# A change to a kernel

A Trainium2 kernel in raw Bass. Each change is traced through the code before it is run; then its result is given, and at the end why.

## The inputs

From the reference program:

~~~python
kernel_name = 'mk_seq_preln_d4_jaxref_r8_d32b67'
~~~

The reference program's inputs, by name, type and shape:

~~~text
L0_attn_hidden_states: float32 [2, 1024, 128]
L0_attn_w_attn: float32 [128, 384]
L0_attn_b_attn: float32 [384]
L0_attn_w_proj: float32 [128, 128]
L0_attn_b_proj: float32 [128]
L0_ffn_w_gate: int32 [384, 128]
L0_ffn_w_up: int32 [384, 128]
L0_ffn_w_down: int32 [128, 384]
L1_attn_Wq: float32 [128, 128]
L1_attn_bq: float32 [128]
L1_attn_Wk: float32 [128, 128]
L1_attn_bk: float32 [128]
L1_attn_Wv: float32 [128, 128]
L1_attn_bv: float32 [128]
L1_ffn_base_W: float32 [128, 128]
L1_ffn_base_b: float32 [128]
L1_ffn_shared_A: float32 [16, 128]
L1_ffn_shared_B: float32 [128, 16]
L1_ffn_routed_A: float32 [6, 16, 128]
L1_ffn_routed_B: float32 [6, 128, 16]
L1_ffn_router_W: float32 [6, 128]
L1_ffn_router_b: float32 [6]
L2_attn_Wq: float32 [128, 128]
L2_attn_bq: float32 [128]
L2_attn_Wk: float32 [128, 128]
L2_attn_bk: float32 [128]
L2_attn_Wv: float32 [128, 128]
L2_attn_bv: float32 [128]
L2_attn_Wo: float32 [128, 128]
L2_attn_bo: float32 [128]
L2_ffn_gate_w: float32 [128, 8]
L2_ffn_w1: float32 [8, 128, 256]
L2_ffn_b1: float32 [8, 256]
L2_ffn_w2: float32 [8, 256, 128]
L2_ffn_b2: float32 [8, 128]
L2_ffn_ln_g: float32 [8, 128]
L2_ffn_ln_b: float32 [8, 128]
L3_attn_W_qkv: float32 [128, 3072]
L3_attn_RF: float32 [16, 64, 64]
L3_attn_W_out: float32 [1024, 128]
L3_attn_b_out: float32 [128]
L3_ffn_gate_w: float32 [8, 128]
L3_ffn_w1: float32 [8, 512, 128]
L3_ffn_w2: float32 [8, 128, 512]
L3_ffn_w3: float32 [8, 512, 128]
~~~

## The kernel

This version passes the check below. Parts that the changes do not touch are left out, as marked.

~~~python
import collections
import itertools
from contextlib import ExitStack
import numpy as np
import concourse.bass as bass
from concourse import mybir
F32 = mybir.dt.float32
BF16 = mybir.dt.bfloat16
F32R = mybir.dt.float32r
I32 = mybir.dt.int32
ALU = mybir.AluOpType
ACT = mybir.ActivationFunctionType
AX = mybir.AxisListType
P = 128
B, S, D = 2, 1024, 128
T = B * S
NT = T // P
CH = 512
NC = T // CH
TPC = CH // P
LN_EPS = 1e-5
class Part:
    def __init__(self, ready, tensor=None, vector=None, scalar=None, gpsimd=None, sync=None,
                 before_norm=None, bias=None, early=True):
        self.ready, self.before_norm, self.bias, self.early = ready, before_norm or {}, bias, early
        self.tensor, self.vector, self.scalar, self.gpsimd, self.sync = tensor, vector, scalar, gpsimd, sync
class Norm:
    def __init__(self, nc, m, k, before, biased, counted):
# ... lines 29 to 34 stand in the diff
        return NC * self.k + c + 1
    def biased_value(self, c):
        return NC * self.biased + c + 1
# ... lines 38 to 43 left out
    def loads(self, n):
        area = self.k % 2
        self.m.loads[area] += n
        return self.m.loaded[area], 16 * self.m.loads[area]
    def done(self, c):
        return NC * self.counted + c + 1
    def after(self, dve, c):
        self.statistics(dve, c)
        if c and self.early:
            self.normalise(dve, c - 1)
    def vector(self, dve):
        while self.counted_stats < NC:
            self.statistics(dve, self.counted_stats)
        while self.counted_xn < NC:
            self.normalise(dve, self.counted_xn)
    def statistics(self, dve, c):
        nc, m = self.nc, self.m
        assert c == self.counted_stats
        self.counted_stats += 1
        dve.wait_ge(*self.before.ready[c])
        for t in range(c * TPC, (c + 1) * TPC):
            last = nc.vector.bn_stats(m.stats[:, t, :], m.x[:, t, :])
        last.then_inc(m.ln_var, 1)
        dve.wait_ge(m.ln_var, 2 * self.value(c) - 1)
        for t in range(c * TPC, (c + 1) * TPC):
            last = nc.vector.bn_aggr(m.meanvar[:, t, :], m.stats[:, t, :])
        last.then_inc(m.ln_var, 1)
    def normalise(self, dve, c):
        nc, m = self.nc, self.m
        self.counted_xn += 1
        dve.wait_ge(m.ln_rstd, 2 * self.value(c))
        for t in range(c * TPC, (c + 1) * TPC):
            last = nc.vector.tensor_scalar(m.xn[:, t, :], m.x[:, t, :], m.meanvar[:, t, 0:1],
                                           m.rstd[:, t:t + 1], ALU.subtract, ALU.mult)
        last.then_inc(m.ln_xn, 1)
    def gpsimd(self, pool, bias):
        nc, m = self.nc, self.m
        if self.k == 0:
            pool.wait_ge(m.set_up, 2)
# ... lines 83 to 88 left out
        for c in range(NC):
            if self.split:
                cs = slice(c * CH, (c + 1) * CH)
                high, low = self.split
                pool.wait_ge(m.x_high_set, self.split_value(c))
                nc.gpsimd.tensor_tensor(low[:, cs], m.xnT[:, cs], high[:, cs].bitcast(F32), ALU.subtract).then_inc(m.x_low_set, 1)
            if bias is not None and not self.bias_late:
                self.add_bias(pool, bias, c)
# ... lines 97 to 114 stand in the diff
                pe.wait_ge(m.ln_xnT, self.value(n - len(self.banks)))
            for j in range(TPC):
                last = nc.tensor.transpose(m.ps[:, self.banks[n % len(self.banks)], j * P:(j + 1) * P], m.xn[:, n * TPC + j, :], m.ident[:, :])
            last.then_inc(m.ln_turned, 1)
            self.turned += 1
# ... lines 120 to 122 left out
    def copy_xnT(self, act, c):
        nc, m = self.nc, self.m
        while self.copied < min(c + 1, NC):
            n = self.copied
            act.wait_ge(m.ln_turned, self.value(n))
            nc.scalar.activation(m.xnT[:, n * CH:(n + 1) * CH], m.ps[:, self.banks[n % len(self.banks)], :], ACT.Copy).then_inc(m.ln_xnT, 1)
            if self.split:
                act.wait_ge(m.ln_xnT, self.value(n))
                nc.scalar.activation(self.split[0][:, n * CH:(n + 1) * CH], m.xnT[:, n * CH:(n + 1) * CH], ACT.Copy).then_inc(m.x_high_set, 1)
            self.copied += 1
def l0_attn(nc, m, A, sem, sb, norm):
    H, HD, PAD, GH = 16, 8, 32, 4
# ... lines 135 to 137 left out
    QC = S // CH
    SLOTS_Q, SLOTS_K = (0, 0, 0, 1, 1, 2), (0, 1, 2, 1, 0, 0)
    RUNS = [[(0, 0, 1, 3), (1, 3, 1, 2), (2, 5, 1, 1)], [(0, 0, 1, 1), (0, 4, 1, 2), (1, 1, 2, 2), (2, 2, 1, 1)]]
# ... lines 141 to 144 left out
    BUFS, RING, LAG = 3, 6, 3
# ... lines 146 to 148 left out
    log_high, log_low = (m.rounded.take(f"l0a_log_{n}", [P, S], F32R) for n in ("high", "low"))
# ... lines 150 to 152 left out
    bqk = sb("l0a_bqk", [P, 2])
    bv = sb("l0a_bv", [P, D])
    weight = sb("l0a_weight", [P, S])
    identb = sb("l0a_identb", [P, P], BF16)
    before = sb("l0a_before", [P, CH + P], BF16)
    parts = sb("l0a_parts", [P, 3, 2, 2 * CH], BF16)
    vones = sb("l0a_vones", [P, NT, H, HD + 1])
    qs = sb("l0a_qs", [P, BUFS, 2, S], BF16)
    ks = sb("l0a_ks", [P, BUFS, 2, S], BF16)
    negmax = sb("l0a_negmax", [P, 2, GH, TB])
    negrest = sb("l0a_negrest", [P, GH, TPC])
    logw = sb("l0a_logw", [P, S])
    masked = sb("l0a_masked", [P, S])
    nrest = sb("l0a_nrest", [P, GH, TB])
# ... lines 167 to 172 stand in the diff
    o = m.xn
# ... lines 174 to 180 stand in the diff
    stack_in = [sem(f"l0a_stack_in{n}") for n in range(BUFS)]
    mrows_in = [sem(f"l0a_mrows_in{n}") for n in range(BUFS)]
    a_mm, max_set, nsplit, nparts_set, n_turned, mrows_set = (sem(f"l0a_{n}") for n in ("a_mm", "max_set", "nsplit", "nparts_set", "n_turned", "mrows_set"))
# ... lines 184 to 188 left out
    GROUPS = [(qc, kt) for qc in range(QC) for kt in range(TB - 1, TPC * qc - 1, -1)]
    NG = len(GROUPS)
    LAST = [max(n for n, g in enumerate(GROUPS) if g[0] == qc) for qc in range(QC)]
# ... lines 192 to 194 left out
    def probs(g):
        i = g % RING
        return m.xnT[:, :].rearrange("p (h n) -> p h n", h=GH) if i == 0 else ring[:, i - 1, :, :]
# ... lines 198 to 262 left out
    BANK, FREED, EXPS = {}, {}, {}
    def rounds():
# ... lines 265 to 274 left out
        for what, u, n in schedule():
# ... lines 276 to 283 left out
            if what == "turn_num":
                freed[what, u, n] = (o_set, u * QC + n + 1)
        for k, job in enumerate(jobs):
# ... lines 287 to 297 stand in the diff
            sp.dma_start(before[:, at:at + P], A["L0_attn_before"][:, half, :]).then_inc(w_in, 16)
        ones = A["L0_attn_tail"][STACKED:LONG, :].unsqueeze(1).broadcast_to([LONG - STACKED, 2, S])
        for buf in range(BUFS):
            for e in range(2):
                sp.dma_start(ks[HALF * e + STACKED:HALF * e + LONG, buf, :, :], ones).then_inc(tails_in, 16)
        for c in range(NC):
            for j in range(2):
# ... lines 305 to 315 stand in the diff
            if u + 2 < UNITS:
                stack(sp, u + 2)
    def maxima(sp, u):
        sp.wait_ge(mrows_set, u + 1)
        for h in range(GH):
            rows = qs[HALF * (h % 2) + STACKED:HALF * (h % 2) + LONG, u % BUFS, h // 2, :]
            sp.dma_start(rows, mrows[3 * h:3 * h + 3, u % 2, :]).then_inc(mrows_in[u % BUFS], 16)
    def stack(sp, u):
        b, g = divmod(u, G)
        sp.wait_ge(parts_out[b], OUT)
        if u >= BUFS:
            sp.wait_ge(s_mm, 2 * HALVES * (u - BUFS + 1))
        for j, to in enumerate((qs, ks)):
            src = scratch[j].rearrange("s (r h) t -> (s r) h t", h=H)
            for e in range(2):
                first = g * GH + e
                sp.dma_start(to[HALF * e:HALF * e + STACKED, u % BUFS, :, :],
                             src[:, first:first + 3:2, b * S:(b + 1) * S]).then_inc(stack_in[u % BUFS], 16)
    STACK, OUT = 16 * 4, 16 * QC * (len(RUNS[0]) + len(RUNS[1]))
# ... lines 335 to 343 left out
        nc.gpsimd.tensor_tensor(e, e, weight[:, at:at + k].unsqueeze(1).broadcast_to([P, 2, k]), ALU.mult).then_inc(weighed, 1)
    def set_ones(pool):
# ... lines 346 to 351 stand in the diff
        nc.gpsimd.tensor_scalar(logw[:, :], logw[:, :], 1 / SCALE, None, ALU.mult).then_inc(log_steps, 1)
        nc.gpsimd.tensor_scalar(masked[:, :], weight[:, :], 0.0, -1e30, ALU.is_le, ALU.mult).then_inc(log_steps, 1)
        pool.wait_ge(log_steps, 4)
# ... lines 355 to 367 stand in the diff
                n = 2 * c + j
                if n >= 4:
                    pe.wait_ge(rest_set, n - 3)
# ... lines 371 to 374 left out
                mm = nc.tensor.matmul(m.ps[:, 4, t % TPC * P:(t % TPC + 1) * P], m.xnT[:, t * P:(t + 1) * P], w[:, 2, :], start=True, stop=True)
            mm.then_inc(v_mm, 1)
# ... lines 377 to 382 stand in the diff
            return BANK[job]
        def scores_by_query(u, n):
            kind, i, pair = PIECES[n]
            k = u * NP + n
            if n == 0:
                pe.wait_ge(stack_in[u % BUFS], STACK * (u // BUFS + 1))
            wd = piece_width(n)
            first = S - wd if kind == "far" else i * P
            for e in range(2):
# ... lines 392 to 394 left out
                nc.tensor.matmul(m.ps[:, (2 * k + e) % MAX_BANKS, 0:wd], qs[rows, u % BUFS, pair, i * P:(i + 1) * P],
                                      ks[rows, u % BUFS, pair, first:first + wd], start=True, stop=True).then_inc(a_mm, 1)
# ... lines 397 to 402 left out
        def scores_by_key(u, at):
# ... lines 404 to 406 left out
            if n == 0 and p == 0:
                pe.wait_ge(mrows_in[u % BUFS], 16 * GH * (u // BUFS + 1))
# ... lines 409 to 429 left out
        def times_v(u, n):
# ... lines 431 to 437 left out
            if kt == TB - 1:
                if u * QC + qc:
                    pe.wait_ge(num_out, u * QC + qc)
# ... lines 441 to 446 left out
        def turn_numerators(u, qc):
# ... lines 448 to 450 left out
            for j in range(TPC):
                mm = nc.tensor.transpose(m.ps[:, bank, j * P:(j + 1) * P], numT[:, k % 2, j * P:(j + 1) * P], m.ident[:, :])
# ... lines 453 to 458 left out
        for c in range(NC):
            pe.wait_ge(o_set, min(UNITS * QC, (c // QC + 1) * G * QC))
            for j in range(TPC):
                mm = nc.tensor.transpose(m.ps[:, c, j * P:(j + 1) * P], o[:, c * TPC + j, :], m.ident[:, :])
# ... lines 463 to 466 left out
                mm = nc.tensor.matmul(m.ps[:, c, j * P:(j + 1) * P], oT[:, j * P:(j + 1) * P], wo[:, :], start=True, stop=True)
            mm.then_inc(y_mm, 1)
# ... lines 469 to 483 stand in the diff
                high(n + 1)
            mid(n)
            if n + 1 == 2 * QC:
                high(n + 1)
        act.wait_ge(log_steps, 1)
        nc.scalar.activation(logw[:, :], logw[:, :], ACT.Ln).then_inc(log_steps, 1)
        nc.scalar.activation(identr, m.ident[:, :], ACT.Copy)
        act.wait_ge(log_steps, 5)
        nc.scalar.activation(log_high, logw[:, :], ACT.Copy).then_inc(log_steps, 1)
        def exp(u, at):
            n, p = at
# ... lines 495 to 500 stand in the diff
                act.wait_ge(s_mm, 2 * h + e + 1)
                nc.scalar.activation(probs(g)[:, 2 * p + e, 0:wd], m.ps[:, BANK[h, e], 0:wd], ACT.Exp, scale=SCALE).then_inc(exps, 1)
        def take_numerators(u, qc):
            k = u * QC + qc
# ... lines 505 to 507 left out
            nc.scalar.activation(numT[:, k % 2, :], m.ps[:, 7, :], ACT.Copy).then_inc(num_out, 1)
        def take_maxima(u, _):
            act.wait_ge(n_turned, u + 1)
            bank = m.ps[:, BANK["turn_max", u, 0], :].bitcast(BF16)
            nc.scalar.activation(mrows[:, u % 2, :], bank[0:GH * 3, :], ACT.Copy).then_inc(mrows_set, 1)
# ... lines 513 to 516 left out
        for c in range(NC):
# ... lines 518 to 520 left out
            nc.scalar.activation(oT, m.ps[:, c, :], ACT.Copy).then_inc(oT_set, 1)
    def vector(dve, after):
        def left_of_high(n):
            c = n // 2
            cs = slice(c % 2 * CH, (c % 2 + 1) * CH)
            dve.wait_ge(high_set, n + 1)
# ... lines 527 to 547 stand in the diff
        def maximum(u, n):
            kind, i, pair = PIECES[n]
            k = u * NP + n
# ... lines 551 to 562 left out
        def split_maxima(u, _):
# ... lines 564 to 570 left out
            nc.vector.tensor_tensor(nrest[:, :, :], mine, part(0), ALU.subtract).then_inc(nsplit, 1)
# ... lines 572 to 574 left out
            nc.vector.tensor_tensor(part(2), nrest[:, :, :], part(1), ALU.subtract).then_inc(nparts_set, 1)
        def divide(u, qc):
# ... lines 577 to 579 left out
            turned = m.ps[:, BANK["turn_num", u, qc], :].rearrange("p (t h e) -> p t h e", h=GH, e=PAD)
            r = rec[:, k % 2, :].rearrange("p (t h) -> p t h", h=GH)
            nc.vector.reciprocal(r, turned[:, :, :, HD]).then_inc(rec_set, 1)
            dve.wait_ge(rec_set, k + 1)
            t0 = b * TB + qc * TPC
            nc.vector.tensor_tensor(o[:, t0:t0 + TPC, g * GH * HD:(g + 1) * GH * HD].rearrange("p t (h e) -> p t h e", e=HD),
                                    turned[:, :, :, 0:HD], r.unsqueeze(3).broadcast_to([P, TPC, GH, HD]), ALU.mult).then_inc(o_set, 1)
# ... lines 587 to 596 left out
    m.spent += [(p_mm, 2 * NC), (high_set, 2 * NC), (rest_set, 2 * NC), (mid_set, 2 * NC), (low_set, 2 * NC), (v_mm, NC), (v_set, NC),
                (a_mm, 2 * NP * UNITS), (max_set, 2 * NP * UNITS), (nparts_set, UNITS), (n_turned, UNITS), (mrows_set, UNITS),
                (s_mm, 2 * HALVES * UNITS), (weighed, POOL_COUNT[-1]), (pv_mm, NG * UNITS), (num_out, QC * UNITS),
                (num_turned, QC * UNITS), (rec_set, QC * UNITS), (o_set, QC * UNITS), (o_turned, NC), (oT_set, NC), (y_mm, NC), (v_ones, 2),
                (cleared, 1), (nsplit, 3 * UNITS), (tails_in, 16 * 2 * BUFS), (log_steps, 7)]
# ... lines 602 to 608 stand in the diff
    SCALE = 1.0 / 127.0
    m.rounded.fresh()
    x_high, x_low = norm.split_xnT()
# ... lines 612 to 616 left out
    w_in, w_all = norm.loads(1)
# ... lines 618 to 623 left out
    def widen(act):
        act.wait_ge(w_in, w_all)
        nc.scalar.activation(w_up[:, :, :], wi[:, 0:2, :], ACT.Copy).then_inc(w_set, 1)
        nc.scalar.activation(w_down[:, :], wi[:, 2, :], ACT.Copy, scale=SCALE * SCALE).then_inc(w_set, 1)
    def tensor(pe):
        def gates(c):
            norm.wait_xnT(pe, c)
            cs = slice(c * CH, (c + 1) * CH)
            for f in range(FT):
# ... lines 633 to 635 left out
                for half in range(2):
                    out, lhsT = m.ps[:, 2 * (s % 2) + half, :], w_up[:, half, f * P:(f + 1) * P]
                    nc.tensor.matmul(out, lhsT, x_high[:, cs], start=True, stop=False)
                    nc.tensor.matmul(out, lhsT, x_low[:, cs], start=False, stop=True).then_inc(up_done, 1)
# ... lines 640 to 659 left out
    def vector(dve, after):
        def add(c):
            dve.wait_ge(down_done, c + 1)
            xs = m.x[:, c * TPC:(c + 1) * TPC, :]
            nc.vector.tensor_tensor(xs, m.ps[:, 4 + c % 2, :].rearrange("p (j d) -> p j d", d=D), xs, ALU.add).then_inc(x_done, 1)
            after(dve, c)
        for c in range(NC):
            for f in range(FT):
                s = c * FT + f
                dve.wait_ge(up_done, 2 * s + 2)
                dve.wait_ge(sg_done, s + 1)
                nc.vector.tensor_tensor(hT[:, c % 2, f, :], m.ps[:, 2 * (s % 2) + 1, :], sg[:, s % 2, :], ALU.mult).then_inc(h_done, 1)
            if c:
                add(c - 1)
        add(NC - 1)
    return Part([(x_done, norm.done(c)) for c in range(NC)], tensor=tensor, vector=vector, scalar=scalar, sync=sync,
                before_norm={"scalar": widen})
def l1_attn(nc, m, A, sem, sb, norm):
    H, HD = 16, 8
# ... lines 679 to 686 left out
    bias = sb("l1a_bias", [P, 5, D])
# ... lines 688 to 693 left out
    w_in, w_all = norm.loads(8)
# ... lines 695 to 699 left out
    def sync(sp):
# ... lines 701 to 705 left out
        sp.dma_start(bias[:, 0, :], A["L1_attn_bkv"][0:1, :].broadcast_to([P, D])).then_inc(w_in, 16)
        sp.dma_start(bias[:, 1, :], A["L1_attn_bkv"][1:2, :].broadcast_to([P, D])).then_inc(w_in, 16)
        sp.dma_start(bias[:, 4, :], A["L1_attn_bkv"][1:2, :].broadcast_to([P, D])).then_inc(w_in, 16)
    def widen(dve):
        dve.wait_ge(w_in, w_all)
# ... lines 711 to 713 left out
    def rotate(pe):
        pe.wait_ge(w_in, w_all)
# ... lines 716 to 720 left out
    def take_rotated(act):
        act.wait_ge(rot_mm, 1)
        nc.scalar.activation(w[:, 2:4, :].rearrange("p a b -> p (a b)"), m.ps[:, 0, 0:2 * P], ACT.Copy)
        nc.scalar.activation(bias[:, 2:4, :].rearrange("p a b -> p (a b)"), m.ps[:, 0, 2 * P:4 * P], ACT.Copy).then_inc(rot_set, 1)
# ... lines 725 to 739 left out
    def vector(dve, after):
        count = [0]
        def then(ins):
            ins.then_inc(step, 1)
            count[0] += 1
            dve.wait_ge(step, count[0])
        for n, t in enumerate(ORDER):
            dve.wait_ge(mm_done, n + 1)
            dst, k, b0 = (kv0[:, t, :, :], 2, 0) if t < HB else (qkv1[:, t - HB, :, :], 3, 2)
            nc.vector.tensor_tensor(dst, m.ps[:, n % 4, 0:k * D].rearrange("p (a d) -> p a d", d=D), bias[:, b0:b0 + k, :],
                                    ALU.add).then_inc(taken, 1)
        for half in range(2):
            dve.wait_ge(taken, 8 * half + 8)
            hs = slice(half * TPC, (half + 1) * TPC)
            q1, k1, v1 = (qkv1[:, hs, j, :] for j in range(3))
            k0, v0 = (kv0[:, hs, j, :] for j in range(2))
            tile = lambda a: a.rearrange("p (t d) -> p t d", d=D)
            heads = lambda a: a.rearrange("p (g e) -> p g e", e=HD)
            nc.vector.tensor_tensor(tile(prod[:, 0, :]), q1, k0, ALU.mult)
            then(nc.vector.tensor_tensor(tile(prod[:, 1, :]), q1, k1, ALU.mult))
            then(nc.vector.tensor_reduce(sc[:, :, :].rearrange("p a b -> p (a b)"),
                                         prod[:, :, :].rearrange("p a (g e) -> p (a g) e", e=HD), AX.X, ALU.add))
            then(nc.vector.tensor_tensor(mx[:, :], sc[:, 0, :], sc[:, 1, :], ALU.max))
            then(nc.vector.tensor_tensor(sc[:, :, :], sc[:, :, :], mx[:, :].unsqueeze(1).broadcast_to([P, 2, TPC * H]), ALU.subtract))
            x0 = m.x[:, hs, :]
            x1 = m.x[:, HB + half * TPC:HB + (half + 1) * TPC, :]
            nc.vector.scalar_tensor_tensor(out=x0, in0=v0, scalar=0.5, in1=x0, op0=ALU.mult, op1=ALU.add).then_inc(x_done, 1)
            after(dve, half)
            dve.wait_ge(exps, half + 1)
            then(nc.vector.scalar_tensor_tensor(out=tot[:, :], in0=ex[:, 0, :], scalar=1.0, in1=ex[:, 1, :], op0=ALU.add, op1=ALU.add))
            then(nc.vector.reciprocal(tot[:, :], tot[:, :]))
            then(nc.vector.tensor_tensor(ex[:, :, :], ex[:, :, :], tot[:, :].unsqueeze(1).broadcast_to([P, 2, TPC * H]), ALU.mult))
            weight = lambda j: ex[:, j, :].rearrange("p (t h) -> p t h", h=H).unsqueeze(3).broadcast_to([P, TPC, H, HD])
            split = lambda a: a.rearrange("p t (h e) -> p t h e", e=HD)
            part = lambda j: prod[:, j, :].rearrange("p (t h e) -> p t h e", h=H, e=HD)
            then(nc.vector.tensor_tensor(part(0), split(v0), weight(0), ALU.mult))
            then(nc.vector.tensor_tensor(part(1), split(v1), weight(1), ALU.mult))
            then(nc.vector.tensor_tensor(prod[:, 0, :], prod[:, 0, :], prod[:, 1, :], ALU.add))
            then(nc.vector.tensor_tensor(x1, x1, tile(prod[:, 0, :]), ALU.add))
            assert count[0] == STEPS * (half + 1)
        after(dve, 2)
        after(dve, 3)
    return Part([(x_done, 1), (x_done, 2), (step, STEPS), (step, 2 * STEPS)], tensor=tensor, vector=vector, scalar=scalar, sync=sync,
                before_norm={"vector": widen, "tensor": rotate, "scalar": take_rotated})
def l1_ffn(nc, m, A, sem, sb, norm):
# ... lines 785 to 797 left out
    w_in, w_all = norm.loads(4)
    filled = sem("l1f_filled")
    h_mm, step, exps = sem("l1f_h_mm"), sem("l1f_step"), sem("l1f_exps")
    h_set, turned, hT_set = sem("l1f_h_set"), sem("l1f_turned"), sem("l1f_hT_set")
# ... lines 802 to 806 left out
    def tensor(pe):
        pe.wait_ge(w_in, w_all)
# ... lines 809 to 815 left out
        for c in range(NC + 1):
            if c < NC:
# ... lines 818 to 822 left out
                mm.then_inc(turned, 1)
# ... lines 824 to 834 left out
    def scalar(act):
# ... lines 836 to 838 left out
        for c in range(NC):
            act.wait_ge(turned, c + 1)
            if c >= 2:
                act.wait_ge(y_mm, c - 1)
            nc.scalar.activation(hT[:, c % 2, :], m.ps[0:HID, 4 + c % 2, :], ACT.Copy).then_inc(hT_set, 1)
    STEP_D = 3 + RANK_STEPS
    def vector(dve, after):
        count = [0]
        def then(ins):
            ins.then_inc(step, 1)
            count[0] += 1
            dve.wait_ge(step, count[0])
        L = r.logits
        then(nc.vector.memset(L[:, :, E:EP], -3e38))
        dve.wait_ge(w_in, w_all)
        hview = lambda c: m.ps[:, c, 0:TPC * W].rearrange("p (j w) -> p j w", w=W)
        for c in range(NC):
            dve.wait_ge(h_mm, c + 1)
            ts = slice(c * TPC, (c + 1) * TPC)
            nc.vector.tensor_copy(h[:, ts, E * R:HID], hview(c)[:, :, E * R:HID])
            ins = nc.vector.tensor_tensor(L[:, ts, 0:E], hview(c)[:, :, HID:W], rb[:, :].unsqueeze(1).broadcast_to([P, TPC, E]), ALU.add)
            if c == NC - 1:
                then(ins)
        ranks(nc, then, m, r, EP)
        bc = lambda a: a.unsqueeze(2).broadcast_to([P, NT, EP])
        then(nc.vector.tensor_tensor(e_[:, :, :], L[:, :, :], bc(r.first[:, :]), ALU.subtract))
        then(nc.vector.tensor_tensor(sel_[:, :, :], r.is_first[:, :, :], r.is_second[:, :, :], ALU.add))
        assert STEP_D <= count[0], count[0]
        dve.wait_ge(exps, 1)
        then(nc.vector.tensor_reduce(z[:, :], e_[:, :, :], AX.X, ALU.add))
        then(nc.vector.reciprocal(z[:, :], z[:, :]))
        then(nc.vector.tensor_tensor(sel_[:, :, :], sel_[:, :, :], e_[:, :, :], ALU.mult))
        then(nc.vector.tensor_tensor(sel_[:, :, :], sel_[:, :, :], bc(z[:, :]), ALU.mult))
        then(nc.vector.tensor_reduce(tot[:, :], sel_[:, :, :], AX.X, ALU.add))
        then(nc.vector.tensor_scalar(tot[:, :], tot[:, :], 1e-6, None, ALU.add))
        then(nc.vector.reciprocal(tot[:, :], tot[:, :]))
        then(nc.vector.tensor_tensor(wte[:, :, :], sel_[:, :, :], bc(tot[:, :]), ALU.mult))
        for c in range(NC):
            ts = slice(c * TPC, (c + 1) * TPC)
            for j in range(TPC):
                t = c * TPC + j
                ins = nc.vector.tensor_tensor(h[:, t, 0:E * R].rearrange("p (e r) -> p e r", r=R),
                                              hview(c)[:, j, 0:E * R].rearrange("p (e r) -> p e r", r=R),
                                              wte[:, t, 0:E].unsqueeze(2).broadcast_to([P, E, R]), ALU.mult)
            ins.then_inc(h_set, 1)
        for c in range(NC):
            dve.wait_ge(y_mm, c + 1)
            dve.wait_ge(m.biased, norm.biased_value(c))
            xs = m.x[:, c * TPC:(c + 1) * TPC, :]
            nc.vector.tensor_tensor(xs, m.ps[:, 6 + c % 2, :].rearrange("p (j d) -> p j d", d=D), xs, ALU.add).then_inc(x_done, 1)
            after(dve, c)
    return Part([(x_done, norm.done(c)) for c in range(NC)], tensor=tensor, vector=vector, scalar=scalar, sync=sync, bias="L1_ffn_base_b")
def l2_attn(nc, m, A, sem, sb, norm):
    H, HD = 16, 8
    G = H // 4
    PAD = 32
# ... lines 895 to 898 left out
    bqk = sb("l2a_bqk", [P, 2])
    bv = sb("l2a_bv", [P, D])
# ... lines 901 to 916 left out
    norm.bias_late = True
    w_in, w_all = norm.loads(6)
# ... lines 919 to 925 left out
    def sync(sp):
        sp.dma_start(w[:, :, :], A["L2_attn_w"]).then_inc(w_in, 16)
        sp.dma_start(wo[:, :], A["L2_attn_wo"]).then_inc(w_in, 16)
        sp.dma_start(bqk[:, :], A["L2_attn_bqk"]).then_inc(w_in, 16)
        sp.dma_start(bv[:, :], A["L2_attn_bv"].broadcast_to([P, D])).then_inc(w_in, 16)
        sp.dma_start(causal[:, :], A["causal"]).then_inc(w_in, 16)
        sp.dma_start(hmask[:, :], A["hmask"]).then_inc(w_in, 16)
    def clear(pool):
        pool.wait_ge(w_in, w_all)
# ... lines 935 to 949 left out
    def tensor(pe):
        pe.wait_ge(w_in, w_all)
        for c in range(NC):
            norm.wait_xnT(pe, c)
            cs = slice(c * CH, (c + 1) * CH)
            for j in range(2):
# ... lines 956 to 958 left out
                nc.tensor.matmul(m.ps[:, n % 4, :], w[:, j, :], m.xnT[:, cs], start=True, stop=True).then_inc(p_mm, 1)
# ... lines 960 to 1031 left out
    def scalar(act):
        for n in range(2 * NC):
# ... lines 1034 to 1038 left out
            nc.scalar.activation(pos[:, n % 2, :], m.ps[:, n % 4, :], ACT.Relu, bias=bqk[:, n % 2:n % 2 + 1]).then_inc(expd_set, 1)
        for c in range(NC):
            act.wait_ge(k_turned, c + 1)
            nc.scalar.activation(ktok[:, c * TPC:(c + 1) * TPC, :].rearrange("p t d -> p (t d)"), m.ps[:, 5, :], ACT.Copy).then_inc(ktok_set, 1)
        def oT_copy(c):
            act.wait_ge(o_turned, c + 1)
            nc.scalar.activation(oT[:, :], m.ps[:, 6, :], ACT.Copy).then_inc(oT_set, 1)
        for t in range(NT):
# ... lines 1047 to 1049 left out
            nc.scalar.activation(numT[:, t % 2, :], m.ps[:, 4, :], ACT.Copy).then_inc(n_out, 1)
# ... lines 1051 to 1053 left out
    def vector(dve, after):
        def lower(n):
# ... lines 1056 to 1058 left out
            nc.vector.tensor_scalar(low[:, n % 2, :], m.ps[:, n % 4, :], bqk[:, n % 2:n % 2 + 1], 0.0, ALU.add, ALU.min).then_inc(lowered, 1)
        dve.wait_ge(w_in, w_all)
        nc.vector.tensor_reduce(own[:, :], hmask[:, :].rearrange("p (g j) -> p j g", j=4), AX.X, ALU.add).then_inc(own_set, 1)
        lower(0)
        for n in range(2 * NC):
            if n + 1 < 2 * NC:
                lower(n + 1)
            if n % 2:
# ... lines 1067 to 1070 left out
                nc.vector.tensor_tensor(vpad[:, ts, :, 0:HD], m.ps[:, 4, :].rearrange("p (t h e) -> p t h e", h=H, e=HD),
                                        bv[:, :].rearrange("p (h e) -> p h e", e=HD).unsqueeze(1).broadcast_to([P, TPC, H, HD]), ALU.add).then_inc(v_set, 1)
# ... lines 1073 to 1090 left out
        def divide(t):
            dve.wait_ge(n_turned, t + 1)
            turned = m.ps[:, 5, :].rearrange("p (h e) -> p h e", e=PAD)
            nc.vector.tensor_scalar(den[:, t % 2, :], turned[:, :, HD], 1e-6, None, ALU.add).then_inc(den_set, 1)
# ... lines 1095 to 1115 left out
    return Part([(x_done, norm.done(c)) for c in range(NC)], tensor=tensor, vector=vector, scalar=scalar, gpsimd=gpsimd, sync=sync,
                before_norm={"gpsimd": clear}, bias="L2_attn_bo", early=False)
def l2_ffn(nc, m, A, sem, sb, norm):
# ... lines 1119 to 1147 left out
    w_in = [sem(f"l2f_w_in{u}") for u in range(2)]
    logits, step, exps = sem("l2f_logits"), sem("l2f_step"), sem("l2f_exps")
    wte_set, turned, wteT_set, lnb_mm, lnb_added = (sem(f"l2f_{n}") for n in ("wte_set", "turned", "wteT_set", "lnb_mm", "lnb_added"))
# ... lines 1151 to 1166 left out
    def tensor(pe):
# ... lines 1168 to 1173 left out
        def up(n):
            e, c = divmod(n, NC)
            cs = slice(c * CH, (c + 1) * CH)
# ... lines 1177 to 1180 left out
            for f in range(FT):
# ... lines 1182 to 1185 left out
                nc.tensor.matmul(out, w1_low[:, e % 2, fs], x_high[:, cs], start=False, stop=True).then_inc(up_done, 1)
# ... lines 1187 to 1203 left out
        def turn_weights():
            pe.wait_ge(wte_set, 1)
            for c in range(NC):
# ... lines 1207 to 1210 left out
                mm.then_inc(turned, 1)
# ... lines 1212 to 1390 left out
def l3_attn(nc, m, A, sem, sb, norm):
# ... lines 1392 to 1416 left out
    recip, high, rest = (phik[:, n // 2, n % 2 * CH:(n % 2 + 1) * CH] for n in range(3))
    norm.banks = (7,)
    w_in, w_all = norm.loads(8)
# ... lines 1420 to 1445 left out
    def before_norm(pe):
        pe.wait_ge(w_in, w_all)
# ... lines 1448 to 1452 left out
    def tensor(pe):
# ... lines 1454 to 1482 left out
        def turn_s(b):
            pe.wait_ge(s_out, B)
# ... lines 1485 to 1530 left out
        def finish(c):
            pe.wait_ge(n_rec, N_REC * (c + 1))
            pe.wait_ge(tail_act, 2 * (c // (NC // B)) + 2)
# ... lines 1534 to 1558 left out
    def scalar(act):
        for n in range(4):
            act.wait_ge(prod, n + 1)
            nc.scalar.activation(wrf_high[:, 4 * n:4 * n + 4, :].rearrange("p a b -> p (a b)"), m.ps[:, n, :], ACT.Copy).then_inc(prod_high, 1)
    def low_products(dve):
        dve.wait_ge(w_in, w_all)
        nc.vector.tensor_copy(sel[:, :, :], sel_in).then_inc(sel_set, 1)
        for n in range(4):
            dve.wait_ge(prod_high, n + 1)
            flat = lambda a: a[:, 4 * n:4 * n + 4, :].rearrange("p a b -> p (a b)")
            nc.vector.tensor_tensor(flat(wrf_low), m.ps[:, n, :], flat(wrf_high).bitcast(F32), ALU.subtract).then_inc(prod_low, 1)
    def scalar_main(act):
# ... lines 1571 to 1589 left out
        def tail_copy(b, dst, n):
            act.wait_ge(tail_mm, n)
            nc.scalar.activation(dst.rearrange("p (a b) c -> p a (b c)", a=2), m.ps[:, 6:8, :], ACT.Copy).then_inc(tail_act, 1)
# ... lines 1593 to 1604 left out
    def vector(dve, after):
# ... lines 1606 to 1612 left out
        def reciprocals(c, step):
# ... lines 1614 to 1622 left out
            elif step == 5:
                dve.wait_ge(n_rec, done + 4)
                nc.vector.tensor_copy(high.bitcast(F32R), recip).then_inc(n_rec, 1)
                nc.vector.tensor_scalar(rest, recip, rows[:, 1:2], None, ALU.mult).then_inc(n_rec, 1)
            elif step == 6:
# ... lines 1628 to 1630 left out
                nc.vector.scalar_tensor_tensor(out=rn[:, c % 2, :], in0=high, scalar=rows[:, 0:1], in1=rest, op0=ALU.mult, op1=ALU.add).then_inc(n_rec, 1)
# ... lines 1632 to 1653 left out
    return Part([(x_done, norm.done(c)) for c in range(NC)], tensor=tensor, vector=vector, scalar=scalar_main, sync=sync,
                before_norm={"tensor": before_norm, "scalar": scalar, "vector": low_products}, bias="L3_attn_b_out")
def l3_ffn(nc, m, w_dram, gate_dram, sem, sb, sb_late, norm):
# ... lines 1657 to 1662 left out
    RING = 4
# ... lines 1664 to 1701 left out
    w_in = sem("l3f_w_in")
# ... lines 1703 to 1709 left out
    turned, xgT_set, up_done, sg_done, h_done, down_done, y_set = (m.again() for _ in range(7))
# ... lines 1711 to 1745 left out
    def gpsimd(pool):
        def gather(s):
            if s >= RING:
                pool.wait_ge(*turned(s - RING + 1))
# ... lines 1750 to 1763 left out
    def tensor(pe):
# ... lines 1765 to 1784 left out
        def turn(s):
# ... lines 1786 to 1788 left out
            nc.tensor.transpose(m.ps[:, 6 + s % 2, 0:P], xg[:, s % RING, :], m.ident[:, :]).then_inc(turned.sem, 1)
# ... lines 1790 to 1820 left out
    def scalar(act):
# ... lines 1822 to 1828 left out
        for s in range(TILES):
# ... lines 1830 to 1839 left out
            nc.scalar.activation(y[:, s % RING, :], m.ps[:, 4 + s % 2, 0:D], ACT.Copy).then_inc(y_set.sem, 1)
    TB = NX // 4
    def vector(dve, after):
# ... lines 1843 to 1851 left out
        def distances():
            nc.vector.tensor_tensor(d1[:, :, :], bc(r.first[:, :]), L[:, :, :], ALU.subtract).then_inc(shifted.sem, 1)
# ... lines 1854 to 1929 left out
        def copy_turned(s):
            dve.wait_ge(*turned(s + 1))
# ... lines 1932 to 1967 left out
    r.logits, r.is_first, r.is_second, r.tmp, r.rest = (
        sb(f"{name}_{n}", [P, NT, E]) for n in ("logits", "is_first", "is_second", "tmp", "rest"))
# ... lines 1970 to 1988 left out
BIASES = ["L0_attn_b_proj", "L1_ffn_base_b", "L2_attn_bo", "L3_attn_b_out"]
# ... lines 1990 to 1995 left out
        self.sem, self.spent = sem, spent
# ... lines 1997 to 2015 left out
def program(nc, A, out, parts):
    with ExitStack() as ctx:
        def sb(name, shape, dt=F32):
            return ctx.enter_context(nc.sbuf_tensor(name, shape, dt))
        def sem(name):
            return ctx.enter_context(nc.semaphore(name))
        m = Memory()
        m.ps = ctx.enter_context(nc.psum_tensor("ps", [P, 8, 512], F32))
# ... lines 2024 to 2029 left out
        m.ident = sb("ident", [P, P])
        m.descending = sb("descending", [P, 8])
        m.stats = sb("stats", [P, NT, 6])
        m.meanvar = sb("meanvar", [P, NT, 2])
        m.vareps = sb("vareps", [P, NT])
# ... lines 2035 to 2041 stand in the diff
        m.biased, m.x_done = sem("biased"), sem("x_done")
        m.ln_xn, m.ln_turned, m.ln_xnT = sem("ln_xn"), sem("ln_turned"), sem("ln_xnT")
# ... lines 2044 to 2047 left out
        m.bias_of = {name: m.bias[:, n, :] for n, name in enumerate(BIASES)}
# ... lines 2049 to 2052 left out
        start = Part([(m.x_in[c], 16) for c in range(NC)])
        built = []
        for k, name in enumerate(parts):
            sb = arenas[k % 2].fresh()
            norm = Norm(nc, m, k, built[-1][1] if built else start, sum(p.bias is not None for _, p in built),
                        sum(p.ready[0][0] is m.x_done for _, p in built))
# ... lines 2059 to 2076 left out
            built.append((norm, part))
        last = built[-1][1]
        following = {id(a): b for (a, _), (b, _) in zip(built, built[1:])}
        def after(norm):
            return following[id(norm)].after if id(norm) in following else lambda dve, c: None
        block = ctx.enter_context(nc.Block())
        @block.sync
        def _(sp):
# ... lines 2085 to 2091 stand in the diff
                sp.dma_start(m_bias, A[name].broadcast_to([P, D])).then_inc(m.consts_in, 16)
            for k, (norm, part) in enumerate(built):
                if k >= 2:
                    for c in range(NC):
                        sp.wait_ge(*built[k - 2][1].ready[c])
# ... lines 2097 to 2099 left out
            for c in range(NC):
                sp.wait_ge(*last.ready[c])
                sp.dma_start(out_view[:, c * TPC:(c + 1) * TPC, :], m.x[:, c * TPC:(c + 1) * TPC, :]).then_inc(m.out_written, 16)
            sp.wait_ge(m.out_written, 16 * NC)
        @block.tensor
        def _(pe):
            for norm, part in built:
                if "tensor" in part.before_norm:
                    part.before_norm["tensor"](pe)
                if part.tensor:
                    part.tensor(pe)
        @block.vector
        def _(dve):
# ... lines 2113 to 2119 stand in the diff
            for norm, part in built:
                if "scalar" in part.before_norm:
                    part.before_norm["scalar"](act)
                part.scalar(act)
        @block.gpsimd
        def _(pool):
            nc.gpsimd.memset(m.xn1[:, :, D:D + 1], 1.0).then_inc(m.set_up, 1)
            nc.gpsimd.memset(m.power[:, :], -0.5).then_inc(m.set_up, 1)
            for norm, part in built:
                if "gpsimd" in part.before_norm:
                    part.before_norm["gpsimd"](pool)
                norm.gpsimd(pool, m.bias_of.get(part.bias))
# ... lines 2132 to 2155 left out
    before = np.where(np.tril(np.ones((P, P)), -1) > 0, -1e30, 0)
# ... lines 2157 to 2212 left out
def kernel(**inputs):
# ... lines 2214 to 2217 left out
    A = {k[3:]: nc.dram_tensor(k, v.shape, mybir.dt.from_np(v.dtype), kind="ExternalInput").ap() for k, v in arrays.items()}
    A["scratch"] = nc.dram_tensor("scratch", (2, 6, P, T), BF16, kind="Internal").ap()
# ... lines 2220 to 2223 left out
~~~

## The check

Each version is built for the chip and then run in the instruction-level simulator with its race detector on. The run must end, and the outputs must be finite and agree with the reference within bounds. A version can fail by a data race, a semaphore race, a deadlock, NaN or inf, wrong values, a read of memory that it has not written, or a refusal by the build. The simulator fills memory that was never written with NaN and refuses most reads of bytes that still belong to an earlier tile.

## Change 1, to the kernel above

~~~diff
--- before.py
+++ after.py
@@ -29,6 +29,7 @@
         self.nc, self.m, self.k, self.before, self.biased, self.counted = nc, m, k, before, biased, counted
         self.early = before.early
         self.banks, self.bias_late = (6, 7), False
+        self.inside, self.turn_to = False, [min(c + 2, NC) for c in range(NC)]
         self.split, self.splits_before = None, m.splits
         self.counted_stats = self.counted_xn = self.turned = self.copied = 0
     def value(self, c):
@@ -97,18 +98,18 @@
     def add_bias(self, pool, bias, c):
         nc, m = self.nc, self.m
         if c == 0 and self.k == 0:
-            pool.wait_ge(m.consts_in, 16 * (2 + len(BIASES)))
+            pool.wait_ge(m.consts_in, 16 * (1 + len(BIASES)))
         xs = m.x[:, c * TPC:(c + 1) * TPC, :]
         pool.wait_ge(m.ln_xn, self.value(c))
         nc.gpsimd.tensor_tensor(xs, xs, bias.unsqueeze(1).broadcast_to([P, TPC, D]), ALU.add).then_inc(m.biased, 1)
     def wait_xnT(self, pe, c):
         nc, m = self.nc, self.m
-        if self.turned == 0:
+        if self.turned == 0 and self.k == 0:
+            pe.wait_ge(m.set_up, 2)
+            pe.wait_ge(m.ident_in, 16)
+        elif self.turned == 0:
             pe.wait_ge(*self.before.ready[NC - 1])
-            if self.k == 0:
-                pe.wait_ge(m.set_up, 2)
-                pe.wait_ge(m.consts_in, 16 * (2 + len(BIASES)))
-        while self.turned < min(c + 2, NC):
+        while self.turned < self.turn_to[c]:
             n = self.turned
             pe.wait_ge(m.ln_xn, self.value(n))
             if n >= len(self.banks):
@@ -167,6 +168,7 @@
     nparts = sb("l0a_nparts", [P, 2, TB, GH * 3], BF16)
     mrows = sb("l0a_mrows", [GH * 3, 2, S], BF16)
     ring = sb("l0a_ring", [P, RING - 1, GH, CH])
+    parts_of = [parts, ring[:, 2:4, :, :].rearrange("p a h n -> p (a h n)")[:, 0:6 * CH].bitcast(BF16).rearrange("p (a j n) -> p a j n", a=3, j=2)]
     numT = sb("l0a_numT", [P, 2, CH])
     rest = numT
     rec = sb("l0a_rec", [P, 2, TPC * GH])
@@ -174,7 +176,10 @@
     oT = numT[:, 0, :]
     scratch = A["scratch"]
     parts_out = [sem(f"l0a_parts_out{b}") for b in range(B)]
-    w_in, w_all = norm.loads(8)
+    first_in = sem("l0a_first_in")
+    w_in, w_all = norm.loads(5)
+    norm.inside, norm.bias_late = True, True
+    norm.turn_to = [(c // QC + 1) * QC for c in range(NC)]
     v_ones, cleared, tails_in = sem("l0a_v_ones"), sem("l0a_cleared"), sem("l0a_tails_in")
     p_mm, high_set, rest_set, mid_set, low_set = (sem(f"l0a_{n}") for n in ("p_mm", "high_set", "rest_set", "mid_set", "low_set"))
     v_mm, v_set = sem("l0a_v_mm"), sem("l0a_v_set")
@@ -287,11 +292,12 @@
             if k >= 4:
                 FREED[job] = freed[jobs[k - 4]]
     rounds()
+    def first_loads(sp):
+        sp.dma_start(w[:, :, :], A["L0_attn_w"]).then_inc(first_in, 16)
+        sp.dma_start(bqk[:, :], A["L0_attn_bqk"]).then_inc(first_in, 16)
+        sp.dma_start(bv[:, :], A["L0_attn_bv"].broadcast_to([P, D])).then_inc(first_in, 16)
     def sync(sp):
-        sp.dma_start(w[:, :, :], A["L0_attn_w"]).then_inc(w_in, 16)
         sp.dma_start(wo[:, :], A["L0_attn_wo"]).then_inc(w_in, 16)
-        sp.dma_start(bqk[:, :], A["L0_attn_bqk"]).then_inc(w_in, 16)
-        sp.dma_start(bv[:, :], A["L0_attn_bv"].broadcast_to([P, D])).then_inc(w_in, 16)
         sp.dma_start(weight[:, :], A["L0_attn_weight"]).then_inc(w_in, 16)
         sp.dma_start(identb[:, :], A["L0_attn_ident"]).then_inc(w_in, 16)
         for half, at in enumerate((0, CH)):
@@ -305,11 +311,12 @@
                 sp.wait_ge(low_set, 2 * c + j + 1)
                 for part, slot, step, n in RUNS[j]:
                     dst = scratch[j, slot:slot + step * (n - 1) + 1:step, :, c * CH:(c + 1) * CH].rearrange("s f t -> f s t")
-                    src = parts[:, part, j, c % 2 * CH:(c % 2 + 1) * CH].unsqueeze(1).broadcast_to([P, n, CH])
+                    src = parts_of[c // QC][:, part, j, c % 2 * CH:(c % 2 + 1) * CH].unsqueeze(1).broadcast_to([P, n, CH])
                     sp.dma_start(dst, src).then_inc(parts_out[c // QC], 16)
             if c == QC - 1:
-                for u in range(BUFS):
-                    stack(sp, u)
+                stack(sp, 0)
+        for u in range(1, BUFS):
+            stack(sp, u)
         maxima(sp, 0)
         for u in range(1, UNITS):
             maxima(sp, u)
@@ -346,6 +353,7 @@
         nc.gpsimd.memset(before[:, P:CH], 0.0).then_inc(v_ones, 1)
         nc.gpsimd.memset(vones[:, :, :, HD:HD + 1], 1.0).then_inc(v_ones, 1)
     def gpsimd(pool):
+        pool.wait_ge(low_set, 2 * QC)
         pool.wait_ge(w_in, w_all)
         nc.gpsimd.tensor_scalar(logw[:, :], weight[:, :], 1e-30, None, ALU.max).then_inc(log_steps, 1)
         pool.wait_ge(log_steps, 2)
@@ -355,13 +363,15 @@
         nc.gpsimd.tensor_tensor(logw[:, :], logw[:, :], masked[:, :], ALU.add).then_inc(log_steps, 1)
         pool.wait_ge(log_steps, 6)
         nc.gpsimd.tensor_tensor(log_low, logw[:, :], log_high.bitcast(F32), ALU.subtract).then_inc(log_steps, 1)
+        for c in range(NC):
+            norm.add_bias(pool, m.bias_of["L0_attn_b_proj"], c)
         for u in range(UNITS):
             for n in range(NG):
                 for p in range(2):
                     if u * HALVES + 2 * n + p in BY_POOL:
                         weigh(pool, u, n, p)
     def tensor(pe):
-        pe.wait_ge(w_in, w_all)
+        pe.wait_ge(first_in, 16 * 3)
         for c in range(NC):
             norm.wait_xnT(pe, c)
             for j in range(2):
@@ -377,6 +387,7 @@
         pe.wait_ge(rest_set, 2 * NC)
         pe.wait_ge(v_set, NC)
         pe.wait_ge(tails_in, 16 * 2 * BUFS)
+        pe.wait_ge(w_in, w_all)
         def free_bank(job):
             if job in FREED:
                 pe.wait_ge(*FREED[job])
@@ -469,15 +480,13 @@
     def scalar(act):
         def high(n):
             cs = slice(n // 2 % 2 * CH, (n // 2 % 2 + 1) * CH)
-            if n == 2 * QC:
-                act.wait_ge(parts_out[0], OUT)
-            norm.copy_xnT(act, n // 2 + 1)
+            norm.copy_xnT(act, norm.turn_to[n // 2] - 1)
             act.wait_ge(p_mm, n + 1)
-            nc.scalar.activation(parts[:, 0, n % 2, cs], m.ps[:, n % 4, :], ACT.Identity, bias=bqk[:, n % 2:n % 2 + 1]).then_inc(high_set, 1)
+            nc.scalar.activation(parts_of[n // 2 // QC][:, 0, n % 2, cs], m.ps[:, n % 4, :], ACT.Identity, bias=bqk[:, n % 2:n % 2 + 1]).then_inc(high_set, 1)
         def mid(n):
             cs = slice(n // 2 % 2 * CH, (n // 2 % 2 + 1) * CH)
             act.wait_ge(rest_set, n + 1)
-            nc.scalar.activation(parts[:, 1, n % 2, cs], rest[:, n % 2, :], ACT.Copy).then_inc(mid_set, 1)
+            nc.scalar.activation(parts_of[n // 2 // QC][:, 1, n % 2, cs], rest[:, n % 2, :], ACT.Copy).then_inc(mid_set, 1)
         high(0)
         for n in range(2 * NC):
             if n + 1 < 2 * NC and n + 1 != 2 * QC:
@@ -495,6 +504,8 @@
             g = u * NG + n
             h = 2 * g + p
             wd = width(n)
+            if g == 3 and p == 0:
+                act.wait_ge(parts_out[B - 1], OUT)
             if g >= RING:
                 act.wait_ge(pv_mm, g - RING + 1)
             for e in range(2):
@@ -527,21 +538,29 @@
             if n >= 2:
                 dve.wait_ge(low_set, n - 1)
             nc.vector.scalar_tensor_tensor(out=rest[:, n % 2, :], in0=m.ps[:, n % 4, :], scalar=bqk[:, n % 2:n % 2 + 1],
-                                           in1=parts[:, 0, n % 2, cs], op0=ALU.add, op1=ALU.subtract).then_inc(rest_set, 1)
+                                           in1=parts_of[c // QC][:, 0, n % 2, cs], op0=ALU.add, op1=ALU.subtract).then_inc(rest_set, 1)
+        norm.statistics(dve, 0)
+        norm.statistics(dve, 1)
+        norm.normalise(dve, 0)
+        norm.normalise(dve, 1)
         left_of_high(0)
         for n in range(2 * NC):
             c = n // 2
             cs = slice(c % 2 * CH, (c % 2 + 1) * CH)
             if n + 1 < 2 * NC and n + 1 != 2 * QC:
                 left_of_high(n + 1)
+            if n in (1, 3):
+                norm.statistics(dve, n // 2 + QC)
             if n % 2:
                 dve.wait_ge(v_mm, c + 1)
                 dve.wait_ge(v_ones, 2)
                 nc.vector.tensor_tensor(vones[:, c * TPC:(c + 1) * TPC, :, 0:HD], m.ps[:, 4, :].rearrange("p (t h e) -> p t h e", h=H, e=HD),
                                         bv[:, :].rearrange("p (h e) -> p h e", e=HD).unsqueeze(1).broadcast_to([P, TPC, H, HD]), ALU.add).then_inc(v_set, 1)
             dve.wait_ge(mid_set, n + 1)
-            nc.vector.tensor_tensor(parts[:, 2, n % 2, cs], rest[:, n % 2, :], parts[:, 1, n % 2, cs], ALU.subtract).then_inc(low_set, 1)
+            nc.vector.tensor_tensor(parts_of[c // QC][:, 2, n % 2, cs], rest[:, n % 2, :], parts_of[c // QC][:, 1, n % 2, cs], ALU.subtract).then_inc(low_set, 1)
             if n + 1 == 2 * QC:
+                norm.normalise(dve, QC)
+                norm.normalise(dve, QC + 1)
                 left_of_high(n + 1)
         dve.wait_ge(m.ln_xnT, norm.value(NC - 1))
         nc.vector.memset(m.ps[:, 7, :], 0.0).then_inc(cleared, 1)
@@ -602,7 +621,7 @@
     m.spent += [(stack_in[n], STACK * len(range(n, UNITS, BUFS))) for n in range(BUFS)]
     m.spent += [(mrows_in[n], 16 * GH * len(range(n, UNITS, BUFS))) for n in range(BUFS)]
     return Part([(x_done, norm.done(c)) for c in range(NC)], tensor=tensor, vector=vector, scalar=scalar, gpsimd=gpsimd, sync=sync,
-                before_norm={"gpsimd": set_ones}, bias="L0_attn_b_proj")
+                before_norm={"gpsimd": set_ones, "sync": first_loads}, bias="L0_attn_b_proj")
 def l0_ffn(nc, m, A, sem, sb, norm):
     F = 384
     FT = F // P
@@ -2035,7 +2054,7 @@
         m.rstd = sb("rstd", [P, NT])
         m.power = sb("power", [P, NT])
         m.bias = sb("bias", [P, len(BIASES), D])
-        m.consts_in, m.x_in, m.set_up, m.out_written = sem("consts_in"), [sem(f"x_in{c}") for c in range(NC)], sem("set_up"), sem("out_written")
+        m.consts_in, m.ident_in, m.x_in, m.set_up, m.out_written = sem("consts_in"), sem("ident_in"), [sem(f"x_in{c}") for c in range(NC)], sem("set_up"), sem("out_written")
         m.ln_var, m.ln_rstd = sem("ln_var"), sem("ln_rstd")
         m.loaded, m.loads = [sem("loaded0"), sem("loaded1")], [0, 0]
         m.splits, m.x_high_set, m.x_low_set = 0, sem("x_high_set"), sem("x_low_set")
@@ -2085,7 +2104,10 @@
             x_view = A["x"].rearrange("(t p) d -> p t d", p=P)
             for c in range(NC):
                 sp.dma_start(m.x[:, c * TPC:(c + 1) * TPC, :], x_view[:, c * TPC:(c + 1) * TPC, :]).then_inc(m.x_in[c], 16)
-            sp.dma_start(m.ident[:, :], A["ident"]).then_inc(m.consts_in, 16)
+                if c == 0:
+                    sp.dma_start(m.ident[:, :], A["ident"]).then_inc(m.ident_in, 16)
+                if c == 1 and "sync" in built[0][1].before_norm:
+                    built[0][1].before_norm["sync"](sp)
             sp.dma_start(m.descending[:, :], A["descending"]).then_inc(m.consts_in, 16)
             for n, name in enumerate(BIASES):
                 m_bias = m.bias[:, n, :]
@@ -2113,7 +2135,8 @@
             for norm, part in built:
                 if "vector" in part.before_norm:
                     part.before_norm["vector"](dve)
-                norm.vector(dve)
+                if not norm.inside:
+                    norm.vector(dve)
                 part.vector(dve, after(norm))
         @block.scalar
         def _(act):
~~~

### Trace

**Step 1. The hunks in order.**
- Norm init: new `inside` and `turn_to`, default `[2,3,4,4]`, the old bound.
- `add_bias`: `consts_in` threshold drops from 96 to 80.
- `wait_xnT`: for k=0, waits on `set_up` and the new `ident_in`; the loop is bounded by `turn_to[c]`.
- `l0_attn` buffers: `parts_of`, a second parts buffer inside `ring` slots 2 and 3.
- `l0_attn` loads: `first_in` (3 DMAs), `loads(5)`, `inside`, `bias_late`, `turn_to = [2,2,4,4]`.
- Sync: `first_loads` split out; `parts_of[c // QC]` as DMA source; only `stack(sp, 0)` stays inside the loop.
- Pool: waits `low_set` 4; `add_bias` moves behind the log steps.
- PE: `first_in` 48 first, `w_in` later.
- ACT: the `parts_out[0]` wait is removed; `parts_out[1]` is awaited at g=3.
- DVE: statistics and normalise run inside the part.
- Program: `ident_in`, reordered loads, `norm.vector` skipped when `inside`.

**Step 2. Load counts.** `sync` now sends wo, weight, identb and two halves of `before` on `w_in`: 5 DMAs, matching `loads(5)`, so 80. `first_loads` sends w, bqk and bv, and PE waits 48. `consts_in` gets descending plus four biases, 80, as awaited. `ident_in` gets 16. Every wait is for the full count, so the partial-count hazard that the Trainium skill's DMA page describes (an intermediate value does not tell which bytes landed) does not arise.

**Step 3. Readers of the moved loads.** PE reads `w` after `first_in`. ACT reads `bqk` after `p_mm`, which PE raises later than `first_in`. DVE reads `bqk` after `high_set` and `bv` after `v_mm`; both follow the same wait. Pool reads `weight` after its own `w_in`. PE reaches `identb`, `before` and `wo` only in the later phases, behind the moved `pe.wait_ge(w_in, w_all)`. ACT copies `m.ident` after `p_mm` waits, hence after PE's transposes and `ident_in`. Each read has an order chain to its load.

**Step 4. Is the norm complete without `norm.vector`?** No earlier part supplies an `after` to k=0, so DVE itself must do c=0..3. It runs `statistics` 0 and 1, then `normalise` 0 and 1. At n=1, `n // 2 + QC` = 0+2 = 2; at n=3 it is 3. After n=3 (`n + 1 == 2 * QC`) it runs `normalise` 2 and 3. The assertion `c == self.counted_stats` meets 0,1,2,3. `ln_var` reaches 2(c+1) in order, with internal waits at 1, 3, 5, 7. `ln_xn` rises 1..4 in order. Each `statistics` waits on `x_in[c]`. All four chunks are covered.

**Step 5. Can the interleaving deadlock?** Pool runs `set_ones`, then `norm.gpsimd`, whose rstd lines are left out; `normalise` asks for `ln_rstd` 2, 4, 6, 8.
- Start: DVE has finished both first statistics before asking for `ln_rstd` 2, so Pool can serve 0 and 1.
- PE at c=0 transposes 0 and 1 into banks 6 and 7, needing `ln_xn` 1 and 2, already produced. ACT `high(0)` copies up to `turn_to[0]-1` = 1, and PE then projects.
- Middle, n=1: DVE does `left_of_high(2)`, statistics 2, then needs `v_mm` 1 and `v_ones` 2. The latter comes from `set_ones`, ahead of Pool's norm work.
- n=3: statistics 3, `v_mm` 2, `mid_set` 4. ACT performs `mid(3)` before `high(4)`, so `mid_set` 4 does not depend on chunk 2. DVE issues low 4, then normalises 2 and 3; Pool has `ln_var` 6 and 8.
- PE at c=2 then transposes 2 and 3, with `ln_xnT` 1 and 2 freeing banks 6 and 7. `high(4)` copies them, after which `p_mm` 5 follows.
- Last, n=7: `left_of_high(7)` was issued in trip 6, needing `low_set` 6, already issued by trip 5. No cycle appears.

Pool's new wait for `low_set` 4 comes after `norm.gpsimd`, so rstd for 2 and 3 is not trapped behind it.

**Step 6. Shape of `parts_of[1]`.** `ring[:, 2:4]` is 2×4×512 = 4096 fp32 elements per partition. The slice takes 3072; as BF16 that is 6144 = 3×2×1024, equal to `parts`. Slots 2 and 3 are contiguous, so the merge is a single run. It is SBUF, used by ACT, DVE and DMA, each of which may access it.

**Step 7. Does the alias collide?** `probs(g)` uses slot `g % 6 - 1`, so slots 2 and 3 belong to g=3 and g=4; g=1 and 2 use slots 0 and 1, and g=0 uses `xnT`. ACT is the first probability writer there, and at g=3, p=0 it waits `parts_out[B - 1]` ≥ OUT. OUT = 16·2·(3+4) = 224, exactly the DMAs of c=2,3. Those DMAs are issued only after `low_set` 5..8, so DVE's reads and writes of the buffer are also finished. g=4 follows on ACT's queue after that wait has passed. Later weighing and PE reads work on the exp results.

Could that wait hang? SP reaches the c=2,3 DMAs after `stack(sp, 0)`, which needs only `parts_out[0]`. `low_set` 8 needs work preceding `exp` on ACT. Nothing SP awaits there depends on g=3.

**Step 8. The removed `parts_out[0]` wait.** It guarded overwriting `parts` with chunks 2 and 3. Those now go to `parts_of[1]`, via `c // QC` or `n // 2 // QC` in every high, mid, rest and low operand. `parts` is written once, so the guard has no remaining hazard.

**Step 9. Stacks.** `stack(0)` runs at c=1, then 1 and 2 after the loop; the later `stack(sp, u + 2)` line continues from 3 at u=1. Buffers 0, 1, 2 are each first filled once. `stack_in` values keep their order.

**Step 10. PSUM.** Projections use `n % 4`, V bank 4, transposes 6 and 7. For n≥4, `rest_set` n−3 frees a projection bank: n=4 needs 1. Bank 7's memset waits `ln_xnT` 4. Different engines thus meet these banks only across semaphores; the V bank's reuse wait is in left-out lines and was not touched.

**Step 11. Late bias.** `add_bias(c)` writes `m.x` after `ln_xn` ≥ c+1, so both reads of that chunk are done. It sits after `log_steps` 6, which ACT reaches after its projection work, so `ln_xn` 4 already exists. `norm.gpsimd` skips its own call by `bias_late`, giving four `biased` increments and no doubling. The consumer's wait is in left-out lines; `biased_value` itself is unchanged.

**Step 12. Remaining places.** Dropping `before.ready[NC - 1]` for k=0 removes only x-load waits; PE reads `xn`, covered by `ln_xn`. Two semaphores are added; the total cannot be formed from the printed lines. `ring` grows by nothing. `descending` has later readers whose waits are not printed; Pool still waits for all of `consts_in` before the first bias.

**Step 13. Weighing.** No fault was followed to an end. The riskiest new access is the exponent write over `parts_of[1]` at g=3, closed by `act.wait_ge(parts_out[B - 1], OUT)`. Residual risk lies in the unseen lines and the semaphore total. The forecast is a pass.

Verdict before the run: it passes the check (chance of passing: 86 in 100).

### Result

The version passed the check. It also gave the right result on a Trainium2 chip.

## Why change 1 passed

A near version deadlocked:

~~~text
DeadlockException: Deadlock detected!
simulate(): machine quiescent with 21 timeline(s) still parked — deadlock:
  core 0 I-11837: parked on SemWait { wait: SyncWait { sync_type: semaphore, id: 117, ant_name: Some("ln_turned"), wait_mode: sem_ge_imm, wait_value: Some(3), wait_reg: None }, receive_overhead_ns: 8 }
  core 0 I-13920: parked on SemWait { wait: SyncWait { sync_type: semaphore, id: 108, ant_name: Some("ln_var"), wait_mode: sem_ge_imm, wait_value: Some(6), wait_reg: None }, receive_overhead_ns: 35 }
[cut]
~~~

From that version to this one:

~~~diff
--- before.py
+++ after.py
@@ -30,5 +30,5 @@
         self.early = before.early
         self.banks, self.bias_late = (6, 7), False
-        self.inside = False
+        self.inside, self.turn_to = False, [min(c + 2, NC) for c in range(NC)]
         self.split, self.splits_before = None, m.splits
         self.counted_stats = self.counted_xn = self.turned = self.copied = 0
@@ -110,5 +110,5 @@
         elif self.turned == 0:
             pe.wait_ge(*self.before.ready[NC - 1])
-        while self.turned < min(c + 2, NC):
+        while self.turned < self.turn_to[c]:
             n = self.turned
             pe.wait_ge(m.ln_xn, self.value(n))
@@ -180,4 +180,5 @@
     w_in, w_all = norm.loads(5)
     norm.inside, norm.bias_late = True, True
+    norm.turn_to = [(c // QC + 1) * QC for c in range(NC)]
     v_ones, cleared, tails_in = sem("l0a_v_ones"), sem("l0a_cleared"), sem("l0a_tails_in")
     p_mm, high_set, rest_set, mid_set, low_set = (sem(f"l0a_{n}") for n in ("p_mm", "high_set", "rest_set", "mid_set", "low_set"))
@@ -480,5 +481,5 @@
         def high(n):
             cs = slice(n // 2 % 2 * CH, (n // 2 % 2 + 1) * CH)
-            norm.copy_xnT(act, n // 2 + 1)
+            norm.copy_xnT(act, norm.turn_to[n // 2] - 1)
             act.wait_ge(p_mm, n + 1)
             nc.scalar.activation(parts_of[n // 2 // QC][:, 0, n % 2, cs], m.ps[:, n % 4, :], ACT.Identity, bias=bqk[:, n % 2:n % 2 + 1]).then_inc(high_set, 1)
@@ -489,7 +490,9 @@
         high(0)
         for n in range(2 * NC):
-            if n + 1 < 2 * NC:
+            if n + 1 < 2 * NC and n + 1 != 2 * QC:
                 high(n + 1)
             mid(n)
+            if n + 1 == 2 * QC:
+                high(n + 1)
         act.wait_ge(log_steps, 1)
         nc.scalar.activation(logw[:, :], logw[:, :], ACT.Ln).then_inc(log_steps, 1)
~~~

Two orders must agree. `vector` normalises chunks 2 and 3 only under `if n + 1 == 2 * QC`, after the wait for `mid_set` 4, so nothing before that may need them. `norm.turn_to = [(c // QC + 1) * QC for c in range(NC)]` gives 2, 2, 4, 4: at c=1 PE turns nothing new, and `high(2)` copies only up to chunk 1.

The near version used `min(c + 2, NC)` and `copy_xnT(act, n // 2 + 1)`. At `high(2)` that asks for chunk 2: a wait for `ln_turned` 3, the first parked instruction (likely ACT). PE would need `ln_xn` 3. DVE's trip n=1 begins with `left_of_high(2)`, waiting for `high_set` 3, which `high(2)` would raise. `statistics(dve, 2)` stands behind it, so `ln_var` 6 never comes: the second parked wait, likely Pool's, its lines left out.

The last hunk breaks a second cycle, not run alone: `high(4)` before `mid(3)` would withhold `mid_set` 4 from DVE.

In the earlier passing kernel `norm.vector(dve)` finished all four chunks first, so the old bounds were safe. The rule comes from the code: an in-order queue must not wait for work that depends on an increment standing later in that same queue.

The trace in hindsight. The forecast was right. Step 5 decided it: ACT `high(0)` copying "up to `turn_to[0]-1` = 1", and "`mid(3)` before `high(4)`, so `mid_set` 4 does not depend on chunk 2". It did not run `high(2)` or PE's c=1 trip, where the near version stopped; there `turn_to[1]` is 2, so the same closing holds. Recounted: OUT 224, 6144 BF16 elements, `consts_in` 80, `w_in` 80. Steps 5, 10, 11 and 12 lean on left-out lines: the rstd code, the V-bank wait, the consumer of `biased`, readers of `descending`. The pass settles those doubts and the semaphore total for this build; the chip run also gave the right result.

To carry over. When normalisation is moved inside a consumer's loop, trace every prefetch bound on the other engines (`c + 2`, `n // 2 + 1`) against the trip in which the producer now makes that chunk, including trips where the bound should not advance.
